# A change to a kernel

A Trainium2 kernel in raw Bass. Each change is traced through the code before it is run; then its result is given, and at the end why.

## The inputs

From the reference program:

~~~python
kernel_name = 'mk_flamingo_gated_d2_seqx_r4_3807a4'
~~~

The reference program's inputs, by name, type and shape:

~~~text
x: float32 [16, 256, 256]
ctx_1024: float32 [16, 256, 256]
g_xattn: float32 [2]
g_ffn: float32 [2]
L0_xattn_Wq: float32 [256, 256]
L0_xattn_bq: float32 [256]
L0_xattn_Wk: float32 [256, 256]
L0_xattn_bk: float32 [256]
L0_xattn_Wv: float32 [256, 256]
L0_xattn_bv: float32 [256]
L0_xattn_Wo: float32 [256, 256]
L0_xattn_bo: float32 [256]
L0_ffn_gate_w: float32 [8, 256]
L0_ffn_w1: float32 [8, 256, 896]
L0_ffn_w2: float32 [8, 896, 256]
L0_ffn_w3: float32 [8, 256, 896]
L1_xattn_Wq: float32 [256, 256]
L1_xattn_bq: float32 [256]
L1_xattn_Wk: float32 [256, 256]
L1_xattn_bk: float32 [256]
L1_xattn_Wv: float32 [256, 256]
L1_xattn_bv: float32 [256]
L1_xattn_Wo: float32 [256, 256]
L1_xattn_bo: float32 [256]
L1_ffn_router_weight: float32 [16, 256]
L1_ffn_e_bias: float32 [16]
L1_ffn_gate_w: float32 [16, 128, 256]
L1_ffn_up_w: float32 [16, 128, 256]
L1_ffn_down_w: float32 [16, 256, 128]
L1_ffn_sh_gate_w: float32 [256, 256]
L1_ffn_sh_up_w: float32 [256, 256]
L1_ffn_sh_down_w: float32 [256, 256]
~~~

## The kernel

This version passes the check below. Parts that the changes do not touch are left out, as marked.

~~~python
import math
from contextlib import ExitStack
import numpy as np
import concourse.bass as bass
from concourse import mybir
F32 = mybir.dt.float32
I32 = mybir.dt.int32
F16 = mybir.dt.float16
U32 = mybir.dt.uint32
ACT = mybir.ActivationFunctionType
ALU = mybir.AluOpType
AX = mybir.AxisListType
P = 128
D = 256
KT = D // P
B, S = 16, 256
TT = S // P
NT = B * TT
CAP = 80
RT = 8
RG = NT // RT
# ... lines 22 to 24 left out
G = H // GH
EPS = 1e-5
TILES1 = RT * 4 + 16
ROUTED = TILES1 * P
# ... lines 29 to 35 stand in the diff
GATHER_AT = {-3: (2, 3), -2: (4, 5), -1: (6, 7), 0: (8,), 1: (9,), 2: (10,), 3: (11,), 4: (12,), 5: (13,), 6: (14,), 7: (15,)}
COMBINE_AT = {-2: (2, 3), -1: (4, 5), 0: (6, 7), 1: (8,), 2: (9,), 3: (10,), 4: (11,), 5: (12,), 6: (13,), 7: (14,), 8: (15,)}
SCALE_AT = {-2: (1, 4, 6), 0: (2, 4, 6), 4: (3, 2, 3), 8: (4, 2, 3)}
def flamingo_kernel(nc, a, out):
    def sb(name, shape, dt):
        return nc.alloc_sbuf_tensor(name, shape, dt)
    sem = nc.alloc_semaphore
# ... lines 43 to 57 left out
    psum = nc.alloc_psum_tensor("ps", [P, 8, 512], F32)
    gidx = sb("gather_row", [P, NT, 2], U32)
    gw = sb("gather_weight", [P, NT, 2], F32)
# ... lines 61 to 76 left out
    routed = [nc.dram_tensor(f"routed{b}", (ROUTED, 2 * D), F16, kind="Internal").ap() for b in range(RG)]
# ... lines 78 to 96 left out
    got = [sem(f"g_gathered{u}") for u in range(NB)]
    combined, seq_stats = sem("g_combined"), sem("g_stats")
    in_scaled, scaled = sem("scale_chain_of_attention"), sem("scale_chain_of_experts")
    r_ready, zero_set = sem("r_constants_and_zeros"), sem("zero_set")
    xn_ready, x_hi, x_lo = sem("r_xn_ready"), sem("r_x_hi"), sem("r_x_lo")
# ... lines 102 to 159 left out
    def row_stats(dve, L, m):
        if L == 0:
            dve.wait_ge(x_loaded[m >= 2], 16 if m < 2 else 32)
        else:
            dve.wait_ge(combined, 4 * m + 4)
# ... lines 165 to 172 left out
    def scale_step(dve, L, group, k):
        first, end = SCALE_GROUPS[group]
        if L or group or k:
            dve.wait_ge(in_scaled, SCALE_STEPS * (len(SCALE_GROUPS) * L + group) + k)
        if k == 0:
            dve.wait_ge(seq_stats, 4 * (B * L + end))
        scale_ops(nc.vector, slice(first * TT, end * TT), k).then_inc(in_scaled, 1)
# ... lines 180 to 203 left out
    def route_normalise(act, L, q):
        act.wait_ge(scaled, PAIR_STEPS * (B // 2 * L + q // 2 + 1))
        if q >= 2:
            act.wait_ge(xT_done, B * L + q - 1)
            act.wait_ge(x_lo, B * L + q - 1)
# ... lines 209 to 220 left out
    def route_take(act, L, q, bank):
# ... lines 222 to 224 left out
        if q >= 4 and q % 4 == 0:
            act.wait_ge(lg_done, RG * L + q // 4)
# ... lines 227 to 234 left out
    def route_lower(pool, L, q):
        n, t0 = q // 4, q % 4 * TT
        pool.wait_ge(x_hi, B * L + q + 1)
        pool.tensor_tensor(row_halves[L][:, n % 3, t0:t0 + TT, 1, :], rows_xn[L][:, q % 2, :, :],
                           row_halves[L][:, n % 3, t0:t0 + TT, 0, :], ALU.subtract).then_inc(x_lo, 1)
# ... lines 240 to 317 left out
    def route_scatter(pool, n, j):
        if j == 0:
            pool.wait_ge(r_ready, R_READY)
            pool.wait_ge(idx_ready, n + 1)
            pool.wait_ge(x_lo, 4 * (n + 1))
# ... lines 323 to 325 left out
        pool.indirect_dma_start(disp, bass.IndirectOffsetOnAxis(ap=r_sidx[:, k, n * RT + t:n * RT + t + 1], axis=0),
                                r_xhl[:, n % 3, t, :, :].rearrange("p s d -> p (s d)").bitcast(F32), None,
                                bounds_check=E0 * ROWS0 - 1, oob_is_err=False).then_inc(sent[n % 2], 16)
# ... lines 329 to 331 left out
        last = pool.memset(qT2[:, :, :, :, DH:SLOT], 0.0)
# ... lines 333 to 345 left out
    def setup(v, kT2, qT2, half, later):
# ... lines 347 to 368 left out
        with nc.Block() as block:
            @block.sync
            def _(sp):
# ... lines 372 to 393 left out
                for first, end in ((2, 8), (8, 16)):
                    sp.dma_start(x[:, first * TT:end * TT, :], x_dram[:, first * TT:end * TT, :]).then_inc(x_loaded[1], 16)
# ... lines 396 to 503 left out
    r1_stack = ExitStack()
    E1, K1, NG = 16, 4, 4
    EG = E1 // NG
# ... lines 507 to 518 stand in the diff
                                ("filled", [P, RT], F32), ("tile_no", [P, TILES1], F32), ("digit", [P, QT], F32),
                                ("scores", [P, 2, RT, E1], F32), ("biased", [P, RT, E1], F32),
                                ("pair_max", [P, RT * NG, 2], F32), ("pair_min", [P, RT * NG, 2], F32),
                                ("g1", [P, RT * NG], F32), ("g2", [P, RT * NG], F32), ("g3", [P, RT * NG], F32),
                                ("above", [P, RT, NG, NG], F32), ("equal", [P, RT, NG, NG], F32), ("rank", [P, RT, NG], F32),
                                ("top", [P, RT, 8], F32), ("top_index", [P, RT, 8], U32), ("top_index_f", [P, RT, K1], F32),
                                ("one_hot", [P, RT, K1, E1], F32), ("chosen", [P, RT, E1], F32),
                                ("chosen16", [P, RT, E1], F16), ("picked", [P, RT, K1, E1], F32), ("weight", [P, RT, K1], F32),
# ... lines 527 to 530 left out
            r1[name] = r1_stack.enter_context(nc.sbuf_tensor("r1_" + name, shape, dt))
# ... lines 532 to 547 left out
    def route1_choose(dve, n, part):
        V = nc.vector
        s, sc, oh = r1["scores"][:, n % 2], r1["biased"], r1["one_hot"]
# ... lines 551 to 596 left out
    def route1_place(dve, n, part):
        V = nc.vector
        here = slice(n * RT, (n + 1) * RT)
        pos, tiles, end, first, erow = r1["positions"], r1["tiles"], r1["end"], r1["first"], r1["expert_row"]
# ... lines 601 to 606 left out
            link1(dve, V.tensor_tensor(r1["part"][:, :, :], r1["up_to"][:, :, :],
                                       tiles[:, :].unsqueeze(1).broadcast_to([P, E1, E1]), ALU.mult))
            link1(dve, V.tensor_reduce(end[:, :], r1["part"][:, :, :], AX.X, ALU.add))
# ... lines 610 to 637 left out
            link1(dve, V.tensor_scalar(r1["gather_weight"][:, here, :], tw[:, :, :], SCALE, gate[:, 3:4], ALU.mult, ALU.mult))
# ... lines 639 to 644 left out
    def route1_positions(pe, n, bank):
        pe.wait_ge(m1_ready, n + 1)
        mm, tri, msk = nc.tensor.matmul, r1["tri"], r1["chosen16"]
# ... lines 648 to 652 left out
        for t in range(RT):
            last = mm(psum[:, bank, 256:256 + E1], tri[:, 1, :], msk[:, t, :], start=t == 0, stop=t == RT - 1)
        return last
    def take_positions1(act, n, bank):
        if n:
            act.wait_ge(rows_ready, n)
        nc.scalar.activation(r1["positions"][:, :], psum[:, bank, 128:128 + RT * E1 + E1], ACT.Copy).then_inc(pos1_out, 1)
    def route1_scatter(pool, n, j, halves):
        t, k = j // K1, j % K1
# ... lines 662 to 667 stand in the diff
            return stack.enter_context(nc.sbuf_tensor(f"a{L}_{name}", shape, dt))
        causal_band = L == 1
        SPAN = 3 * P if causal_band else 2 * S
        xin = sb("ctx_in", [P, 2, TT, D], F32)
        xn = sb("xn", [P, 2, TT, D], F32)
        xT = sb("xT", [P, 2, KT, S], F16)
        cT = sb("cT", [P, 2, KT, S], F16)
# ... lines 675 to 679 left out
        K1 = sb("K1", [P, 4, G, S], F16)
# ... lines 681 to 690 left out
        if causal_band:
# ... lines 692 to 697 left out
            rows_xT[1] = sb("rows_xT32", [P, KT, RT * P], F32)
            row_halves[1] = r1["halves"]
# ... lines 700 to 706 stand in the diff
            pool.indirect_dma_start(yb[:, m % NB, t, k, :], None, expert_out,
                                    bass.IndirectOffsetOnAxis(ap=gidx[:, m * TT + t, k:k + 1], axis=0))\
                .then_inc(got[m % NB], 16)
        def combine(dve, m, k):
            if k == 0:
                dve.wait_ge(got[m % NB], 64 * (m // NB + 1))
            else:
                dve.wait_ge(combined, 4 * m + 2)
            for t in range(TT):
                xt = x[:, m * TT + t, :]
                nc.vector.scalar_tensor_tensor(xt, yb[:, m % NB, t, k, :], gw[:, m * TT + t, k:k + 1], xt,
                                               ALU.mult, ALU.add).then_inc(combined, 1)
# ... lines 719 to 746 left out
        def need(eng, name, m, k=0):
            if 0 <= m < B:
                value = (m if name in rope_only else B * L + m) * PER[name] + k + 1
                if waited_for.get((eng, name), 0) < value:
                    waited_for[eng, name] = value
                    eng.wait_ge(asem[name], value)
# ... lines 753 to 771 left out
        with nc.Block() as block:
            @block.sync
            def _(sp):
                def load(m):
                    need(sp, "tc", m - 2)
                    sp.dma_start(xin[:, m % 2, :, :], ctx_dram[m, :, :, :]).then_inc(ctx_in[m % 2], 16)
# ... lines 778 to 805 left out
                for i in range(-3, B):
# ... lines 807 to 820 left out
                    if i + 3 < B:
                        need(sp, "qh", i + 3)
                        need(sp, "ql", i + 3)
# ... lines 824 to 829 stand in the diff
                def input_transposes(m, bank, src, counter):
                    for c in range(KT):
                        for t in range(TT):
                            last = nc.tensor.transpose(psum[:, bank, c * S + t * P:c * S + (t + 1) * P],
                                                       src[:, m % 2, t, c * P:(c + 1) * P], ident32[:, :])
                    last.then_inc(asem[counter], 1)
                def project(t, bank, src, wt, bias, counter):
# ... lines 837 to 846 left out
                def scores_and_maxima(i, s):
# ... lines 848 to 868 left out
                    def score(kt, second):
# ... lines 870 to 877 left out
                        if kt == TT - 1 and second:
                            last.then_inc(asem["sc"], 1)
# ... lines 880 to 1019 left out
            def _(act):
# ... lines 1021 to 1027 left out
                def upper(dst, bank, counter):
                    A(dst, psum[:, bank, :].rearrange("p (c s) -> p c s", c=KT), ACT.Copy).then_inc(asem[counter], 1)
# ... lines 1030 to 1033 left out
                def take(m, k):
                    need(act, "av", m, 2 * k + 1)
                    need(act, "ot", m - 1, 1)
                    A(o[:, 2 * k:2 * k + 2, :], psum[:, 6, :].rearrange("p (g s) -> p g s", g=2), ACT.Copy)\
                     .then_inc(asem["take"], 1)
# ... lines 1039 to 1062 left out
                def route(i, s):
# ... lines 1064 to 1075 left out
                    if i % 4 == 0 and 0 <= n < 2 and s == 3 and L:
                        act.wait_ge(lg_done, RG + n + 1)
                        A(r1["scores"][:, n % 2, :, :], psum[:, 4, 0:RT * E1].rearrange("p (t e) -> p t e", e=E1), ACT.Exp,
                          scale=-1.0).then_inc(sg_ready, 1)
                    if L and s == 3 and i in ROUTE_PLACE and ROUTE_PLACE[i][0] < 2:
                        act.wait_ge(pos_done, RG + ROUTE_PLACE[i][0] + 1)
# ... lines 1082 to 1125 left out
            def _(pool):
# ... lines 1127 to 1139 left out
                def lower_q(m):
                    need(pool, "qh", m)
                    need_slots(pool, "q1", m - 1)
                    first = qT1[:, :, :, :].rearrange("p t h r -> p (t h) r")
                    pool.tensor_tensor(first[:, :, DH:SLOT], qf[:, :, :].rearrange("p t (h d) -> p (t h) d", d=DH),
                                       first[:, :, 0:DH], ALU.subtract).then_inc(asem["ql"], 1)
# ... lines 1146 to 1152 left out
                def route(i, s):
# ... lines 1154 to 1157 left out
                        route_scatter(pool, n, j + s // 2)
                    if L and i in ROUTE_SCATTER1:
                        n, j = ROUTE_SCATTER1[i]
# ... lines 1161 to 1166 stand in the diff
                        if 0 <= i < B and not causal_band:
                            mask(i, s)
                        route(i, s)
# ... lines 1170 to 1187 left out
            def _(dve):
# ... lines 1189 to 1208 left out
                def lower(dst, bank, hi, counter):
                    V.tensor_tensor(dst, psum[:, bank, :].rearrange("p (c s) -> p c s", c=KT), hi, ALU.subtract)\
                     .then_inc(asem[counter], 1)
# ... lines 1212 to 1228 left out
                def normalise(m, t):
                    heads = psum[:, 7, :].rearrange("p (h r) -> p h r", r=SLOT)
                    need(dve, "rd", m, t)
                    V.tensor_tensor(on[:, t, :].rearrange("p (h d) -> p h d", h=H), heads[:, :, 0:DH],
                                    rd[:, t, :].unsqueeze(2).broadcast_to([P, H, DH]), ALU.mult)\
                     .then_inc(asem["on"], 1)
# ... lines 1235 to 1247 left out
                for i in range(-3, B + 3):
                    for s in range(8):
                        x3, x1 = 0 <= i + 3 < B, 0 <= i + 1 < B
                        o1, o2, o3 = 0 <= i - 1 < B, 0 <= i - 2 < B, 0 <= i - 3 < B
                        if s == 3 and o2:
                            need(dve, "y", i - 2)
                            both = x[:, (i - 2) * TT:(i - 1) * TT, :]
# ... lines 1255 to 1315 left out
    x_in = [sem(f"f_x_in{u}") for u in range(3)]
# ... lines 1317 to 1319 left out
    w16 = nc.dram_tensor("experts_f16", (P, 2, 18, 768), F16, kind="Internal").ap()
    def moe0():
        FT = F0 // P
        CH = 256
# ... lines 1324 to 1330 left out
        XB, HB, YB = 3, 4, 2
        wl = w_load
        wh = fb("w_halves", [P, 2, 2, 3, WP0], F16)
# ... lines 1334 to 1338 left out
        ZR = 6
        PIECES = ROUTED // (P * ZR)
# ... lines 1341 to 1343 left out
        E1, WE1 = 18, 768
# ... lines 1345 to 1352 left out
        y_sent = [sem(f"m0f_y_sent{u}") for u in range(YB)]
        zeroed = sem("m0f_zeroed")
        LAST = STEPS * FT
        with nc.Block() as block:
            @block.sync
            def _(sp):
# ... lines 1359 to 1362 left out
                def load(q):
                    if q >= XB:
                        sp.wait_ge(h_done, (q - XB + 1) * FT)
                    if q < RG:
                        sp.wait_ge(sent[q % 2], 256 * (q // 2 + 1))
                    for t in range(CT):
                        r0 = q * CH + t * P
                        sp.dma_start_transpose(xT[:, q % XB, :, t * P:(t + 1) * P], disp[r0:r0 + P, :].bitcast(F16))\
                          .then_inc(x_in[q % XB], 16)
# ... lines 1372 to 1375 left out
                def store_next_layer(e):
                    sp.wait_ge(e_lo, e + 1)
                    sp.dma_start(w16[:, :, e, :], eh[:, e % 2, :, :]).then_inc(e_sent[e % 2], 16)
# ... lines 1379 to 1393 left out
            def _(pool):
# ... lines 1395 to 1403 left out
                for q in range(STEPS):
                    if q < RG * PIECES:
                        r0 = q % PIECES * P * ZR
# ... lines 1407 to 1409 left out
                    pool.dma_start(eo[q * CH:(q + 1) * CH, :].rearrange("(t p) d -> p t d", p=P), y[:, q % YB, :, :])\
                        .then_inc(y_sent[q % YB], 16)
                for u in range(YB):
                    pool.wait_ge(y_sent[u], 16 * (STEPS // YB))
                pool.wait_ge(zeroed, 16 * RG * PIECES)
            @block.tensor
            def _(pe):
                mm = nc.tensor.matmul
                def hidden(v):
                    q, f_ = v // FT, v % FT
                    u = q // NC % 2
                    if f_ == 0:
                        pe.wait_ge(x_in[q % XB], 16 * CT * (q // XB + 1))
# ... lines 1423 to 1434 left out
                def down(v):
# ... lines 1436 to 1440 left out
                    if f_ == 0 and q == 1:
                        pe.wait_ge(pos_read, 2 * RG)
# ... lines 1443 to 1460 left out
            def _(act):
                A = nc.scalar.activation
                def weights(e, m):
# ... lines 1464 to 1466 left out
                    A(wh[:, e % 2, 0, m, :], wl[:, m, :], ACT.Copy).then_inc(w_hi, 1)
# ... lines 1468 to 1482 left out
                for v in range(LAST):
# ... lines 1484 to 1488 left out
                    A(hsb[:, v % 2, :], psum[:, v % HB, 0:CH], ACT.Silu).then_inc(s_done, 1)
# ... lines 1490 to 1496 left out
            def _(dve):
# ... lines 1498 to 1502 left out
                def take(q):
                    dve.wait_ge(d_done, (q + 1) * FT)
                    if q >= YB:
                        dve.wait_ge(y_sent[q % YB], 16 * (q // YB))
                    bank = 4 + 2 * (q % 2)
                    V.tensor_copy(y[:, q % YB, :, :], psum[:, bank:bank + CT, 0:D]).then_inc(y_out, 1)
# ... lines 1509 to 1520 left out
                for v in range(LAST):
# ... lines 1522 to 1531 left out
                    if v % FT == 3 and v >= FT:
                        take(v // FT - 1)
                    if v % (NC * FT) in (FT, 2 * FT, 3 * FT) and v // (NC * FT) + 1 < E0:
                        weights(v // (NC * FT) + 1, v % (NC * FT) // FT - 1)
                take(STEPS - 1)
# ... lines 1537 to 1558 stand in the diff
            return r1["halves"][:, n] if n < 2 else later_halves[:, n - 2]
        hsb = sb("silu", [P, 2, CH], F32)
# ... lines 1561 to 1572 stand in the diff
        t_done, t_out = sem("m1_hidden_turned"), sem("m1_hiddenT_out")
        y_done, y_out, used = sem("m1_y_done"), sem("m1_y_out"), sem("m1_combined")
        y_sent = [sem(f"m1_y_sent{u}") for u in range(YB)]
        stored = sem("stored")
        H0 = CHUNKS0 * FT0
# ... lines 1578 to 1587 stand in the diff
        def unit_of_job(j, i):
            return 2 * j + i if j < JA else U1 + 2 * (j - JA) + i
        def last_unit(l):
            return 2 * l + 1 if l < L0 else U0 + l - L0 if l < L1 else U1 + 2 * (l - L1) + 1
        def gate_and_up(q):
            pair = psum[:, 2 * (q % 2):2 * (q % 2) + 2, :]
            if U0 <= q < U1:
                parts = pair.rearrange("p b (t m f) -> p (b t) m f", t=2, m=2)
                return parts[:, :, 0, :], parts[:, :, 1, :]
            return tuple(pair[:, m, :].rearrange("p (t f) -> p t f", t=QT) for m in range(2))
        def by_tile(t):
            return t.rearrange("p (t f) -> p t f", t=QT)
# ... lines 1600 to 1623 stand in the diff
                    sp.dma_start(eo[r // GROUPS][r0:r0 + CH, :].rearrange("(t p) d -> p t d", p=P), y[:, r % YB, :, :])\
                      .then_inc(y_sent[r % YB], 16)
                def finish(b):
                    sp.wait_ge(used, RT * K1 * (b + 1))
# ... lines 1628 to 1647 stand in the diff
            def _(pool):
                def scatter(b, first, end):
                    if first == 0:
                        pool.wait_ge(rows_ready, b + 1)
                        pool.wait_ge(x_lo, 2 * (b - 1))
                    for j in range(first, end):
                        route1_scatter(pool, b, j, halves(b))
                def gather(b, first, end):
                    if b == 0 and first == 0:
                        pool.wait_ge(x_lo, 4)
                        pool.wait_ge(lg_done, 2)
                    if first == 0:
                        for u in range(YB):
                            pool.wait_ge(y_sent[u], 16 * (b + 1) * GROUPS // YB)
                    for j in range(first, end):
                        t, k = j // K1, j % K1
                        nt = b * RT + t
                        if nt >= GB and k == 0:
                            pool.wait_ge(used, 2 * K1 * ((nt - GB) // 2 + 1))
                        pool.indirect_dma_start(
                            yb[:, nt % GB, k, :], None, eo[b],
                            bass.IndirectOffsetOnAxis(ap=rows[:, nt, k:k + 1], axis=0)).then_inc(got[nt % GB], 16)
# ... lines 1670 to 1680 stand in the diff
                mm = nc.tensor.matmul
                tr = nc.tensor.transpose
                in_bank4 = []
# ... lines 1684 to 1686 left out
                def round_of_xT(n, k):
                    half, c = k // 2, k % 2
                    pe.wait_ge(xn_ready, 2 * (n - 2) + half + 1)
                    bank4_free()
                    in_bank4.append((xT_out, 4 * (n - 2) + k + 1))
                    for t in range(QT):
                        last = tr(psum[:, 4, t * P:(t + 1) * P], xn[:, half * QT + t, c * P:(c + 1) * P], ident32[:, :])
                    last.then_inc(xT_done, 1)
                def router_logits(n):
                    pe.wait_ge(xT_out, 4 * (n - 1))
                    bank4_free()
                    in_bank4.append((sg_ready, n + 1))
                    route1_logits(pe, xT, 4).then_inc(lg_done, 1)
                def positions(n):
                    bank4_free()
                    in_bank4.append((pos1_out, n + 1))
                    route1_positions(pe, n, 4).then_inc(pos_done, 1)
                def rows_in(l):
                    pe.wait_ge(x_in[l % XB], X0[l % XB] + 16 * QT * (l // XB + 1))
                def shared_hidden(j, i):
                    q, l = unit_of_job(j, i), place_of_job(j)
                    rows_in(l)
                    pe.wait_ge(w_in[0], 16)
                    if q >= 2:
                        pe.wait_ge(g_done, H0 + q - 1)
                    for m in range(2):
                        k = 0
# ... lines 1714 to 1721 stand in the diff
                    for half in range(2):
                        if l:
                            pe.wait_ge(y_out, 2 * l - 1 + half)
                        for t in (2 * half, 2 * half + 1):
# ... lines 1726 to 1739 stand in the diff
                    packed = pe.value_load(te[0:1, r // GROUPS, r % GROUPS:r % GROUPS + 1])
                    return [pe.snap((packed >> (4 * t)) & (E1 - 1)) for t in range(QT)]
                def routed_hidden(r, half, experts):
                    q, l = U0 + r, L0 + r
# ... lines 1744 to 1746 left out
                    for t in (2 * half, 2 * half + 1):
                        k = 0
                        for d_ in range(KT):
                            for xs_, ws_ in ((0, 0), (0, 1), (1, 0)):
# ... lines 1751 to 1757 stand in the diff
                        last.then_inc(h_done, 1)
                def turn(r):
# ... lines 1760 to 1762 left out
                    for half in range(2):
                        for t in range(QT):
# ... lines 1765 to 1770 left out
                def routing_piece(r):
                    for n, r0 in PIECES_AT.items():
                        if 1 <= r - r0 <= 4:
                            round_of_xT(n, r - r0 - 1)
                        if r - r0 == 5:
                            router_logits(n)
                        if r - r0 == 8:
# ... lines 1778 to 1797 stand in the diff
                    routed_hidden(r, 0, experts[r])
                    routing_piece(r)
                    if r >= 2:
                        routed_down(r - 2, experts.pop(r - 2))
                    routed_hidden(r, 1, experts[r])
                    if r + 1 < NR:
# ... lines 1804 to 1824 stand in the diff
                def normalise(n, half):
                    if n == 2:
                        act.wait_ge(scaled, SCALED)
                    else:
                        act.wait_ge(xT_done, 2 * half + 2)
                        act.wait_ge(x_lo, half + 1)
                    for t in range(half * QT, (half + 1) * QT):
                        nt = n * RT + t
                        last = A(xn[:, t, :], x[:, nt, :], ACT.Identity, scale=rstd[:, nt:nt + 1], bias=nmr[:, nt:nt + 1])
                    last.then_inc(xn_ready, 1)
                def take(n, k):
                    half, c = k // 2, k % 2
                    if n > 2:
                        act.wait_ge(lg_done, 1)
                    act.wait_ge(xT_done, 4 * (n - 2) + k + 1)
                    A(xT[:, c, half * CH:(half + 1) * CH], psum[:, 4, :], ACT.Copy).then_inc(xT_out, 1)
                def upper(n, half):
                    t0 = half * QT
                    act.wait_ge(xn_ready, 2 * (n - 2) + half + 1)
                    A(halves(n)[:, t0:t0 + QT, 0, :], xn[:, t0:t0 + QT, :], ACT.Copy).then_inc(x_hi, 1)
                def score(n):
                    act.wait_ge(lg_done, n - 1)
                    A(r1["scores"][:, n % 2, :, :], psum[:, 4, 0:RT * E1].rearrange("p (t e) -> p t e", e=E1),
                      ACT.Sigmoid).then_inc(sg_ready, 1)
                def take_positions(n):
                    act.wait_ge(pos_done, n - 1)
                    take_positions1(act, n, 4)
                def silu(q):
                    act.wait_ge(h_done, H0 + q + 1)
                    if q >= 2:
                        act.wait_ge(g_done, H0 + q - 1)
                    A(by_tile(hsb[:, q % 2, :]), gate_and_up(q)[0], ACT.Silu).then_inc(s_done, 1)
                def upper_hidden(q):
                    act.wait_ge(g_done, H0 + q + 1)
                    if U0 <= q < U1:
                        if q >= U0 + 2:
                            act.wait_ge(t_done, q - U0 - 1)
                        A(hm[:, q % 2, 0, :], hp[:, q % 2, :], ACT.Copy).then_inc(hh, 1)
                    else:
                        l = q // 2 if q < U0 else L1 + (q - U1) // 2
                        if l:
                            act.wait_ge(y_done, 2 * l)
                        A(hT[:, q % 2, 0, :], hp[:, q % 2, :], ACT.Copy).then_inc(hh, 1)
                def evict(r):
                    for half in range(2):
                        act.wait_ge(y_done, 2 * (L0 + r) + half + 1)
                        if half == 0 and r >= YB:
                            act.wait_ge(y_sent[r % YB], 16 * (r // YB))
                        A(y[:, r % YB, 2 * half:2 * half + 2, :],
                          psum[:, 6 + half, :].rearrange("p (t d) -> p t d", d=D), ACT.Copy).then_inc(y_out, 1)
                def routing_before(r):
                    for n, r0 in PIECES_AT.items():
                        if 1 <= r - r0 <= 4:
                            take(n, r - r0 - 1)
                        if r - r0 == 5:
                            score(n)
                        if r - r0 == 8:
                            take_positions(n)
                def routing_behind(r):
                    for n, r0 in PIECES_AT.items():
                        if 0 <= r - r0 <= 1:
# ... lines 1886 to 1909 stand in the diff
                    if r:
                        upper_hidden(U0 + r - 1)
                    routing_before(r)
                    if r >= 2:
                        evict(r - 2)
                    routing_behind(r)
                silu(U1)
                silu(U1 + 1)
# ... lines 1918 to 1928 stand in the diff
                    upper_hidden(q + 1)
            @block.vector
            def _(dve):
                V = nc.vector
                def lower(n, half):
                    t0 = half * QT
                    dve.wait_ge(x_hi, 2 * (n - 2) + half + 1)
                    V.tensor_tensor(halves(n)[:, t0:t0 + QT, 1, :], xn[:, t0:t0 + QT, :], halves(n)[:, t0:t0 + QT, 0, :],
                                    ALU.subtract).then_inc(x_lo, 1)
# ... lines 1938 to 1948 left out
                def take_turned(r):
                    dve.wait_ge(t_done, r + 1)
                    dve.wait_ge(y_done, 2 * max(L0, L0 + r - 1))
                    V.tensor_copy(hT[:, r % 2, :, :], turned.rearrange("p (s n) -> p s n", s=2)).then_inc(t_out, 1)
                def combine(pair):
                    for t in range(2):
                        nt = 2 * pair + t
                        dve.wait_ge(got[nt % GB], GOT0 + 16 * K1 * (nt // GB + 1))
                    for k in range(K1):
                        for t in range(2):
                            nt = 2 * pair + t
                            V.scalar_tensor_tensor(x[:, nt, :], yb[:, nt % GB, k, :], gw[:, nt, k:k + 1], x[:, nt, :],
                                                   ALU.mult, ALU.add).then_inc(used, 1)
                        dve.wait_ge(used, 2 * K1 * pair + 2 * (k + 1))
                def add_job(j):
                    l = place_of_job(j)
                    for half in range(2):
                        dve.wait_ge(y_done, 2 * l + half + 1)
                        for t in (2 * half, 2 * half + 1):
                            nt = j * QT + t
                            last = V.scalar_tensor_tensor(x[:, nt, :], psum[:, 6 + half, (t % 2) * D:(t % 2 + 1) * D],
                                                          gate[:, 3:4], x[:, nt, :], ALU.mult, ALU.add)
                        last.then_inc(y_out, 1)
                    dve.wait_ge(y_out, 2 * (l + 1))
                def products_of_job(j):
                    product(unit_of_job(j, 0))
                    product(unit_of_job(j, 1))
                def lowers_of_job(j):
                    lower_hidden(unit_of_job(j, 0))
                    lower_hidden(unit_of_job(j, 1))
                def routing_piece(r):
                    for n, r0 in PIECES_AT.items():
# ... lines 1981 to 1985 left out
                        if r - r0 == 7:
                            route1_choose(dve, n, 2)
                            route1_choose(dve, n, 3)
                            route1_choose(dve, n, 4)
                        if r - r0 == 9:
                            route1_place(dve, n, 0)
                            route1_place(dve, n, 1)
                        if r - r0 == 10:
                            route1_place(dve, n, 2)
                        if r - r0 == 11:
# ... lines 1996 to 2022 stand in the diff
                    if r:
                        product(U0 + r - 1)
                        lower_hidden(U0 + r - 1)
                    routing_piece(r)
# ... lines 2027 to 2041 stand in the diff
    open_route1()
    attention(1)
# ... lines 2044 to 2088 left out
def _layout(inputs):
# ... lines 2090 to 2112 left out
    down = np.concatenate([i["L1_ffn_down_w"], i["L1_ffn_sh_down_w"].reshape(D, 2, P).transpose(1, 0, 2)])
# ... lines 2114 to 2127 left out
~~~

## The check

Each version is built for the chip and then run in the instruction-level simulator with its race detector on. The run must end, and the outputs must be finite and agree with the reference within bounds. A version can fail by a data race, a semaphore race, a deadlock, NaN or inf, wrong values, a read of memory that it has not written, or a refusal by the build. The simulator fills memory that was never written with NaN and refuses most reads of bytes that still belong to an earlier tile.

## Change 1, to the kernel above

~~~diff
--- before.py
+++ after.py
@@ -29,7 +29,7 @@
 EXPERT_ROWS = 8 * B * CAP
 NB = 4
 ROUTE_PLACE = {10: (0, 4), 14: (1, 4), 17: (2, 5)}
-ROUTE_SCATTER1 = {11: (0, 0), 12: (0, 8), 13: (0, 16), 14: (0, 24), 15: (1, 0), 16: (1, 8), 17: (1, 16), 18: (1, 24)}
+ROUTE_SCATTER1 = {11: (0, 0), 12: (0, 8), 13: (0, 16), 14: (0, 24), 15: (1, 0)}
 ROUTED_SEQS = (14, 8)
 ROUTE_SCATTER = {11: (0, 0), 12: (0, 4), 13: (0, 8), 14: (0, 12), 15: (1, 0), 16: (1, 4), 17: (1, 8)}
 SCALE_GROUPS = ((0, 2), (2, 4), (4, 8), (8, 12), (12, 16))
@@ -507,12 +507,13 @@
     QT = 4
     SCALE = 2.5
     GROUPS1 = TILES1 // QT
+    XB1, WE1, ROWS_T = 3, (2 * KT + 2) * P, 2 * KT * QT * P
     sg_ready, m1_ready, pos1_out = sem("r1_scores"), sem("r1_chosen"), sem("r1_positions_out")
     rows_ready, te_ready, r1_chain, ld1 = sem("r1_rows_ready"), sem("r1_tile_experts"), sem("r1_chain"), sem("r1_loaded")
     sent1 = [sem(f"r1_sent{b}") for b in range(RG)]
     r1 = {}
     def open_route1():
-        for name, shape, dt in (("halves", [P, 2, RT, 2, D], F16), ("gather_weight", [P, NT, K1], F32),
+        for name, shape, dt in (("space", [P, XB1 * ROWS_T + 2 * 2 * WE1], F16), ("halves", [P, 2, RT, 2, D], F16), ("gather_weight", [P, NT, K1], F32),
                                 ("routed_row", [P, NT, K1], U32), ("tile_expert", [P, RG, GROUPS1], I32),
                                 ("router", [P, KT, E1], F32), ("e_bias", [P, E1], F32), ("iota", [P, E1], F32),
                                 ("less", [P, NG, NG], F32), ("tri", [P, 2, P], F16), ("up_to", [P, E1, E1], F32),
@@ -662,6 +663,21 @@
         pool.indirect_dma_start(routed[n], bass.IndirectOffsetOnAxis(ap=r1["routed_row"][:, n * RT + t, k:k + 1], axis=0),
                                 halves[:, t, :, :].rearrange("p s d -> p (s d)"), None,
                                 bounds_check=ROUTED - 1, oob_is_err=False).then_inc(sent1[n], 16)
+    w1_in = [sem("m1_shared_weights_in"), sem("m1_routed_weights_in")]
+    def rows_of(place):
+        return r1["space"][:, place % XB1 * ROWS_T:(place % XB1 + 1) * ROWS_T].rearrange("p (a n) -> p a n", a=2 * KT)
+    def shared_weights():
+        return r1["space"][:, XB1 * ROWS_T:].rearrange("p (s e n) -> p s e n", s=2, e=2)
+    def turn_own_rows(sp, place, job, halves):
+        for t in range(QT):
+            sp.dma_start_transpose(rows_of(place)[:, :, t * P:(t + 1) * P],
+                                   halves[:, job % 2 * QT + t, :, :].rearrange("p s d -> p (s d)"))\
+              .then_inc(x_in[place % XB1], 16)
+    def turn_routed_rows(sp, place, r):
+        for t in range(QT):
+            r0 = (r % GROUPS1 * QT + t) * P
+            sp.dma_start_transpose(rows_of(place)[:, :, t * P:(t + 1) * P], routed[r // GROUPS1][r0:r0 + P, :])\
+              .then_inc(x_in[place % XB1], 16)
     def attention(L):
         stack = ExitStack()
         def sb(name, shape, dt):
@@ -700,7 +716,8 @@
         else:
             half = sb("half_above", [P, P], F32)
         if causal_band:
-            yb = sb("gathered", [P, NB, TT, 2, D], F32)
+            yb = r1["space"][:, 0:NB * TT * 2 * D * 2].bitcast(F32)\
+                .rearrange("p (n t k d) -> p n t k d", n=NB, t=TT, k=2)
         def gather(pool, m, t, k):
             if m >= NB and t == 0 and k == 0:
                 pool.wait_ge(combined, 4 * (m - NB + 1))
@@ -824,6 +841,14 @@
                         to_slots(i + 3, qT1, Q1, "q1")
                         if not causal_band:
                             slots_of_k(i + 3)
+                if causal_band:
+                    sp.wait_ge(combined, 4 * B)
+                    sp.dma_start(shared_weights(), w16[:, :, E1:E1 + 2, :]).then_inc(w1_in[0], 16)
+                    sp.wait_ge(x_lo, B + 4)
+                    for j in range(2):
+                        turn_own_rows(sp, j, j, r1["halves"][:, 0])
+                    sp.wait_ge(sent1[0], RT * 4 * 16)
+                    turn_routed_rows(sp, 2, 0)
             @block.tensor
             def _(pe):
                 mm = nc.tensor.matmul
@@ -1161,6 +1186,7 @@
                         if j + s == 0:
                             pool.wait_ge(rows_ready, n + 1)
                             pool.wait_ge(x_lo, B + 4 * (n + 1))
+                        need(pool, "sc", i, s)
                         route1_scatter(pool, n, j + s, r1["halves"][:, n])
                 for i in range(-3, B + 3):
                     for s in range(8):
@@ -1537,22 +1563,21 @@
         f.close()
         r0_stack.close()
     def moe1():
-        NE = E1 + 2
-        WE = (2 * KT + 2) * P
+        WE = WE1
         CH = QT * P
         TILES = TILES1
         ROWS = ROUTED
         GROUPS = GROUPS1
         NR = RG * GROUPS
-        JA, JB = 4, 4
+        JA, JB = 2, 6
         L0, U0 = JA, 2 * JA
         L1, U1 = L0 + NR, U0 + NR
-        XB, YB, GB = 3, 3, 4
+        XB, YB, GB = XB1, 3, 4
         eo = [nc.dram_tensor(f"routed_out{b}", (ROWS, D), F32, kind="Internal").ap() for b in range(RG)]
         stack = ExitStack()
         def sb(name, shape, dt):
             return stack.enter_context(nc.sbuf_tensor("m1_" + name, shape, dt))
-        wh = sb("w_halves", [P, 2, NE, WE], F16)
+        wh, ws = sb("w_halves", [P, 2, E1, WE], F16), shared_weights()
         later_halves = sb("x_halves", [P, 2, RT, 2, D], F16)
         gw, rows, te = r1["gather_weight"], r1["routed_row"], r1["tile_expert"]
         def halves(n):
@@ -1561,12 +1586,11 @@
         hp = sb("hidden", [P, 2, CH], F32)
         hm = sb("hidden_halves", [P, 2, 2, CH], F16)
         hT = sb("hiddenT", [P, 2, 2, CH], F16)
-        xd = sb("rowsT", [P, XB, 2 * KT, CH], F16)
         y = sb("y", [P, YB, QT, D], F32)
         with nc.sbuf_tensor("m1_xn", [P, RT, D], F32) as xn, nc.sbuf_tensor("m1_xT32", [P, KT, RT * P], F32) as xT:
             pass
         yb = sb("gathered", [P, GB, K1, D], F32)
-        w_in = [sem("m1_shared_weights_in"), sem("m1_routed_weights_in")]
+        w_in = w1_in
         xn_ready, xT_done, xT_out = sem("m1_xn_ready"), sem("m1_xT_done"), sem("m1_xT_out")
         x_hi, x_lo = sem("m1_x_hi"), sem("m1_x_lo")
         lg_done, pos_done = sem("m1_logits_done"), sem("m1_positions")
@@ -1578,10 +1602,12 @@
         X0 = [16 * 2 * len(range(u, CHUNKS0, XB)) for u in range(XB)]
         GOT0 = 64 * (B // NB)
         SCALED = 2 * PAIR_STEPS * (B // 2)
-        PIECES_AT = {3: 0}
+        PIECES_AT = {2: -3, 3: 7}
         PER_GROUP = 4
-        PACED = (("scatter", 2, 0), ("scatter", 3, 10), ("gather", 0, 18), ("gather", 1, 28), ("gather", 2, 40))
-        PAIR_AT = {21: 0, 23: 1, 25: 2, 27: 3, 31: 4, 33: 5, 35: 6, 37: 7, 43: 8, 45: 9, 47: 10, 48: 11}
+        PACED = (("scatter", 1, 0, 8, 32), ("scatter", 2, 9, 0, 32), ("gather", 0, 17, 0, 8), ("scatter", 3, 19, 0, 32),
+                 ("gather", 0, 27, 8, 32), ("gather", 1, 33, 0, 32), ("gather", 2, 41, 0, 28))
+        PAIR_AT = {20: 0, 30: 1, 32: 2, 34: 3, 36: 4, 38: 5, 40: 6, 42: 7, 44: 8, 46: 9, 48: 10}
+        COMBINE_BEHIND = {1: 11, 3: 12, 4: 13, 5: 14}
         turned = psum[:, 4, :].bitcast(F16)
         def place_of_job(j):
             return j if j < JA else L1 + j - JA
@@ -1600,24 +1626,20 @@
         with nc.Block() as block:
             @block.sync
             def _(sp):
-                sp.dma_start(wh[:, :, E1:NE, :], w16[:, :, E1:NE, :]).then_inc(w_in[0], 16)
                 def load(l):
                     u = l % XB
                     if l >= XB:
                         sp.wait_ge(h_done, H0 + last_unit(l - XB) + 1)
-                    for t in range(QT):
-                        if l < L0 or l >= L1:
-                            j = l if l < L0 else JA + l - L1
-                            if t == 0 and j >= JA:
-                                sp.wait_ge(x_lo, j - JA + 1)
-                            src = halves(j // 2)[:, j % 2 * QT + t, :, :].rearrange("p s d -> p (s d)")
-                        else:
-                            r = l - L0
-                            if t == 0 and r % GROUPS == 0:
-                                sp.wait_ge(sent1[r // GROUPS], RT * K1 * 16)
-                            r0 = (r % GROUPS * QT + t) * P
-                            src = routed[r // GROUPS][r0:r0 + P, :]
-                        sp.dma_start_transpose(xd[:, u, :, t * P:(t + 1) * P], src).then_inc(x_in[u], 16)
+                    if l >= L1:
+                        j = JA + l - L1
+                        if j >= 4:
+                            sp.wait_ge(x_lo, j - 3)
+                        turn_own_rows(sp, l, j, halves(j // 2))
+                    else:
+                        r = l - L0
+                        if r % GROUPS == 0:
+                            sp.wait_ge(sent1[r // GROUPS], RT * K1 * 16)
+                        turn_routed_rows(sp, l, r)
                 def store(r):
                     sp.wait_ge(y_out, 2 * (L0 + r + 1))
                     r0 = r % GROUPS * CH
@@ -1628,20 +1650,15 @@
                     sp.wait_ge(y_out, 2 * (place_of_job(2 * b + 1) + 1))
                     sp.dma_start(out_dram[:, b * RT:(b + 1) * RT, :], x[:, b * RT:(b + 1) * RT, :]).then_inc(stored, 16)
                 LAG = L0 + XB + 2
-                for l in range(XB):
-                    load(l)
                 for c in range(4):
                     sp.dma_start(wh[:, :, c * 4:(c + 1) * 4, :], w16[:, :, c * 4:(c + 1) * 4, :]).then_inc(w_in[1], 16)
-                for l in range(XB, NR + LAG):
-                    if l < L1 + JB:
-                        load(l)
-                    if l >= LAG:
+                for l in range(XB, L1 + JB):
+                    load(l)
+                    if 0 <= l - LAG < NR:
                         store(l - LAG)
                     if l == 35:
                         finish(0)
-                    if l == 45:
-                        finish(1)
-                for b in range(2, RG):
+                for b in range(1, RG):
                     finish(b)
                 sp.wait_ge(stored, 16 * RG)
             @block.gpsimd
@@ -1670,11 +1687,12 @@
                 OPS = RT * K1
                 for r in range(NR):
                     pool.wait_ge(h_done, H0 + U0 + r)
-                    for what, b, begin in PACED:
-                        first, end = (r - begin) * PER_GROUP, (r - begin + 1) * PER_GROUP
-                        if 0 <= first < OPS:
+                    for what, b, begin, first, end in PACED:
+                        j = first + (r - begin) * PER_GROUP
+                        if first <= j < end:
                             what_of = scatter if what == "scatter" else gather
-                            what_of(b, first, min(end, OPS))
+                            what_of(b, j, min(j + PER_GROUP, end))
+                gather(2, 28, OPS)
                 gather(3, 0, OPS)
             @block.tensor
             def _(pe):
@@ -1714,8 +1732,8 @@
                         for d_ in range(KT):
                             for ws_, xs_ in ((0, 0), (0, 1), (1, 0)):
                                 w0 = (m * KT + d_) * P
-                                last = mm(psum[:, 2 * i + m, :], wh[:, ws_, E1 + i, w0:w0 + P],
-                                          xd[:, l % XB, xs_ * KT + d_, :], start=k == 0, stop=k == 5)
+                                last = mm(psum[:, 2 * i + m, :], ws[:, ws_, i, w0:w0 + P],
+                                          rows_of(l)[:, xs_ * KT + d_, :], start=k == 0, stop=k == 5)
                                 k += 1
                     last.then_inc(h_done, 1)
                 def down(l, products):
@@ -1726,14 +1744,15 @@
                             k, total = 0, 3 * len(products)
                             for u, experts in products:
                                 for hs_, ws_ in ((0, 0), (0, 1), (1, 0)):
-                                    w2 = wh[:, ws_, bass.ds(experts[t], 1), 2 * KT * P:WE].rearrange("p a n -> p (a n)")
+                                    w2 = ws[:, ws_, experts[t], 2 * KT * P:WE] if isinstance(experts[t], int) else \
+                                        wh[:, ws_, bass.ds(experts[t], 1), 2 * KT * P:WE].rearrange("p a n -> p (a n)")
                                     last = mm(psum[:, 6 + half, (t % 2) * D:(t % 2 + 1) * D],
                                               hT[:, u, hs_, t * P:(t + 1) * P], w2, start=k == 0, stop=k == total - 1)
                                     k += 1
                         last.then_inc(y_done, 1)
                 def shared_down(j):
                     pe.wait_ge(hl, H0 + unit_of_job(j, 1) + 1)
-                    down(place_of_job(j), [(i, [E1 + i] * QT) for i in range(2)])
+                    down(place_of_job(j), [(i, [i] * QT) for i in range(2)])
                 def experts_of(r):
                     if r % GROUPS == 0 and r // GROUPS >= 2:
                         pe.wait_ge(te_ready, r // GROUPS + 1)
@@ -1751,7 +1770,7 @@
                                 both = wh[:, ws_, bass.ds(experts[t], 1), 0:2 * KT * P]\
                                     .rearrange("p a (m c n) -> p (a m) c n", m=2, c=KT)[:, :, d_, :]
                                 last = mm(psum[:, 2 * (q % 2) + half, t % 2 * 2 * P:(t % 2 + 1) * 2 * P],
-                                          xd[:, l % XB, xs_ * KT + d_, t * P:(t + 1) * P], both,
+                                          rows_of(l)[:, xs_ * KT + d_, t * P:(t + 1) * P], both,
                                           start=k == 0, stop=k == 5)
                                 k += 1
                     if half:
@@ -1778,20 +1797,12 @@
                             positions(n)
                 shared_hidden(0, 0)
                 shared_hidden(0, 1)
-                for k in range(4):
-                    round_of_xT(2, k)
-                router_logits(2)
+                routing_piece(-2)
+                shared_hidden(1, 0)
+                routing_piece(-1)
+                shared_hidden(1, 1)
                 shared_down(0)
-                shared_hidden(1, 0)
-                shared_hidden(1, 1)
                 shared_down(1)
-                shared_hidden(2, 0)
-                shared_hidden(2, 1)
-                positions(2)
-                shared_down(2)
-                shared_hidden(3, 0)
-                shared_hidden(3, 1)
-                shared_down(3)
                 pe.wait_ge(w_in[1], 64)
                 experts = {0: experts_of(0)}
                 for r in range(NR):
@@ -1804,21 +1815,19 @@
                         experts[r + 1] = experts_of(r + 1)
                     if r >= 1:
                         turn(r - 1)
-                shared_hidden(4, 0)
+                shared_hidden(JA, 0)
                 routed_down(NR - 2, experts[NR - 2])
-                shared_hidden(4, 1)
+                shared_hidden(JA, 1)
                 turn(NR - 1)
-                shared_hidden(5, 0)
+                shared_hidden(JA + 1, 0)
                 routed_down(NR - 1, experts[NR - 1])
-                shared_hidden(5, 1)
-                shared_down(4)
-                shared_hidden(6, 0)
-                shared_hidden(6, 1)
-                shared_down(5)
-                shared_hidden(7, 0)
-                shared_hidden(7, 1)
-                shared_down(6)
-                shared_down(7)
+                shared_hidden(JA + 1, 1)
+                shared_down(JA)
+                for j in range(JA + 2, JA + JB):
+                    shared_hidden(j, 0)
+                    shared_hidden(j, 1)
+                    shared_down(j - 1)
+                shared_down(JA + JB - 1)
             @block.scalar
             def _(act):
                 A = nc.scalar.activation
@@ -1886,24 +1895,19 @@
                             normalise(n, r - r0)
                         if 2 <= r - r0 <= 3:
                             upper(n, r - r0 - 2)
-                normalise(2, 0)
-                normalise(2, 1)
                 silu(0)
                 silu(1)
-                for k in range(4):
-                    take(2, k)
-                upper(2, 0)
-                upper(2, 1)
-                score(2)
                 upper_hidden(0)
                 upper_hidden(1)
-                for j in (1, 2, 3):
-                    for i in range(2):
-                        silu(2 * j + i)
-                    if j == 2:
-                        take_positions(2)
-                    for i in range(2):
-                        upper_hidden(2 * j + i)
+                routing_behind(-3)
+                routing_behind(-2)
+                silu(2)
+                routing_before(-2)
+                routing_behind(-1)
+                silu(3)
+                routing_before(-1)
+                upper_hidden(2)
+                upper_hidden(3)
                 for r in range(NR + 1):
                     if r:
                         silu(U0 + r - 1)
@@ -1918,11 +1922,7 @@
                 evict(NR - 1)
                 upper_hidden(U1)
                 upper_hidden(U1 + 1)
-                silu(U1 + 2)
-                silu(U1 + 3)
-                upper_hidden(U1 + 2)
-                upper_hidden(U1 + 3)
-                for q in (U1 + 4, U1 + 6):
+                for q in range(U1 + 2, U1 + 2 * JB, 2):
                     silu(q)
                     silu(q + 1)
                     upper_hidden(q)
@@ -1996,27 +1996,11 @@
                             route1_place(dve, n, 3)
                             route1_place(dve, n, 4)
                 products_of_job(0)
-                lower(2, 0)
-                lower(2, 1)
                 lowers_of_job(0)
-                for part in range(3):
-                    route1_choose(dve, 2, part)
                 products_of_job(1)
                 add_job(0)
                 lowers_of_job(1)
-                for part in range(3, 5):
-                    route1_choose(dve, 2, part)
                 add_job(1)
-                products_of_job(2)
-                lowers_of_job(2)
-                for part in range(2):
-                    route1_place(dve, 2, part)
-                add_job(2)
-                products_of_job(3)
-                lowers_of_job(3)
-                for part in range(2, 5):
-                    route1_place(dve, 2, part)
-                add_job(3)
                 for r in range(NR + 1):
                     if r >= 2:
                         take_turned(r - 2)
@@ -2027,15 +2011,16 @@
                     if r in PAIR_AT:
                         combine(PAIR_AT[r])
                 take_turned(NR - 1)
-                products_of_job(4)
-                lowers_of_job(4)
-                for j in (5, 6, 7):
+                products_of_job(JA)
+                lowers_of_job(JA)
+                for j in range(JA + 1, JA + JB):
                     products_of_job(j)
                     add_job(j - 1)
                     lowers_of_job(j)
-                add_job(7)
-                for pair in range(12, 16):
-                    combine(pair)
+                    if j - JA in COMBINE_BEHIND:
+                        combine(COMBINE_BEHIND[j - JA])
+                add_job(JA + JB - 1)
+                combine(15)
         stack.close()
     attention(0)
     moe0()
~~~

### Trace

1. Diff in order.
 - ROUTE_SCATTER1 loses i=16..18.
 - `space` is added to r1, with XB1, WE1, ROWS_T, w1_in, rows_of, shared_weights and two turn helpers.
 - Attention's yb becomes a view of `space`.
 - SP gains a prefetch tail in attention(1). Pool gains `need(pool, "sc", i, s)`.
 - moe1: wh shrinks to 16 experts, ws is new, xd goes, JA/JB become 2/6, and PIECES_AT, PACED, PAIR_AT and COMBINE_BEHIND change.
 - SP load/store loop, PE, ACT and DVE prologues and tails are rewritten.

2. Shapes. ROWS_T = 2·2·4·128 = 2048 and WE1 = 6·128 = 768. `space` holds 3·2048 + 4·768 = 9216 fp16, 18432 bytes. yb takes 4·2·2·256·2 = 8192 fp16, bitcast to 4096 fp32 as (4,2,2,256). It lies inside. The weights start at 6144 and view as (2,2,768), matching `w16[:, :, E1:E1+2, :]` with the outer E1 = 16. `ws[..., 512:768]` is 256 wide. Shared experts are ints i, so the isinstance branch is taken.

3. Space. moe1: +18432, wh −6144, xd −12288, net 0. Attention(1): +18432 −16384 = +2048 bytes. The total cannot be formed; growth is small.

4. Does the prefetch overwrite yb while it is read? All three row slots and the weights overlap yb. `sp.wait_ge(combined, 4 * B)` = 64; combine increments TT=2 per (m,k), 4 per m, 64 over 16 m. Only the last combine meets it, and each combine follows its gathers through `got`. Closed by that wait.

5. Sources of the prefetch. `x_lo >= B+4` = 20 is the fourth layer-1 lower: group 0, tiles 0..7, and each lower waited x_hi. Jobs 0 and 1 read exactly those. `sent1[0] >= 512` is 32 scatters of 16, all in i=11..14. routed[0] is complete. The moe0 end waits for w16 are left out. x_in gets 64 per slot above X0, which is what rows_in expects for l=0,1,2. `w_in = w1_in` keeps the 16.

6. Pool's new wait. i is 11..15, inside 0..B-1, k=s. PER is left out; the counter is raised once per score slot. PE's score at (i,s) consumes queries prepared slots earlier, and no printed PE wait there needs the scatter behind this wait. No cycle appears.

7. Scatter of group 1. Attention now does j=0..7, PACED does (1, begin 0, 8..32): r=0..5. scatter's own waits are skipped as first≠0, but Pool already waited rows_ready 2 and x_lo B+8 at i=15. The sources r1["halves"][:,1] and index rows persist. SP needs sent1[1]=512 at l=14 (r=12); Pool is done after r=5.

8. SP loop. l runs 3..55, L1=50. load(3) waits H0+2, load(5) waits H0+5. LAG=7 gives stores 0..47 at l=7..54, complete. Own rows: l=50,51 use halves(1); j=4..7 wait m1 x_lo 1..4.

9. Prologue by hand. PE: hidden(0,0), (0,1), round(2,0), hidden(1,0), round(2,1), hidden(1,1), down 0, down 1. ACT: silu 0,1, upper 0,1, normalise(2,0), (2,1), silu 2, take(2,0), upper(2,0), silu 3, take(2,1), upper_hidden 2,3. round(2,0) waits xn_ready 1, raised before silu 2; silu 2 waits hidden(1,0), issued after the round; round(2,1) waits the take behind silu 2. Acyclic. DVE: add_job(0) waits down 0, which needs only hl of units 0 and 1. upper_hidden(2) waits y_done 2, also down 0.

10. Piece 2 on DVE. No routing_piece runs before r=0. If lower began at r−r0=2 it would be lost at r=−1. The deciding lines 1981 to 1985 are left out. With ACT's upper(2,0) at −1 and upper(2,1) at 0, a lower at offsets 3 and 4 fits. The printed lines show choose 2..4 at 7 (r=4), place at 9..11 (r=6..8), PE positions at 8 (r=5): all reached. Scatter 2 at r=9 waits rows_ready 3 and x_lo 2.

11. Piece 3, r0=7: rounds at r=8..11, logits 12, positions 15, place to 18. normalise(3,half) waits xT_done 2·half+2 and x_lo, so xn is not overwritten early. Scatter 3 at 19..26 precedes load of r=36. The yb gathers alias xn and xT; gather(0) at r=17 waits x_lo 4 and lg_done 2.

12. Gathers and combines. gather 0: j=0..7 at r=17,18; 8..31 at 27..32; gather 1 at 33..40; gather 2 at 41..47 to j=28. Pair 0 at 20. nt=4 (r=29) needs used 8; nt=6 (r=31) needs pair 1 (DVE 30), fed by r=27,28; nt=8 (33) needs pair 2 (32), fed by 29,30. Middle: nt=16 (41) needs pair 6 (40). Last: nt=22 (47) needs pair 9 (46); nt=24 needs pair 10 (48). Pairs 11..14 follow j=3,5,6,7 and 15 ends: all sixteen covered. The y_sent waits are 64, 128, 192, 256.

13. Does finish(0) at l=35 hang? It waits used ≥ 32, pair 3, at DVE r=34, while load(36) (r=34 rows) stands behind it. DVE r=34 needs product 33, whose rows are load(35), already issued; silu 33 and upper_hidden 33 precede evict(32), which alone needs store 29. evict(31) needs store 28, issued before finish. take_turned(32) needs PE turn at r=33. Pool's nt 6,7 are at r=31,32. It clears.

14. Tail. combine(12) after j=5 needs store 47 at l=54, behind load(54), which waits job 3's hidden, already passed. nt=28 needs pair 12, nt=30 pair 13, both earlier than their readers. ACT covers U1..U1+11; PE downs run 2..7 once each. x updates stay on DVE with the waits on used and y_out between them, as the Trainium skill's Vector page asks for same-engine reads after writes.

15. Transposes: the printed ones are all issued from SP, one stream, so the DMA page's corruption case between streams does not arise.

16. Weighing: no fault follows from a printed line. The riskiest new access is the prefetch over yb's bytes, closed by `sp.wait_ge(combined, 4 * B)`. What remains is the hidden lower offset and 2 KiB of growth in attention. The forecast is a pass.

Verdict before the run: it passes the check (chance of passing: 80 in 100).

### Result

The version passed the check.

## Why change 1 passed

A near version deadlocked:

~~~text
DeadlockException: Deadlock detected!
simulate(): machine quiescent with 5 timeline(s) still parked — deadlock:
  Core 0: PE is stuck at I-36676 (EventSemaphore, just before kernel.py:1736): f_x_in1 (Sem212) is 1568 and must be >= 1632. Everything found on this core that adds to it has run; SP I-25281 (DmaTransposeAnt, kernel.py:673) is the last in program order.
  Core 0: DVE is stuck at I-38330 (EventSemaphore, just before kernel.py:1943): f_silu (Sem215) is 342 and must be >= 343. ACT I-37425 (Activation, kernel.py:1866) would add 1, but comes 1 instruction after I-37424, where ACT is stuck; 1 more instruction would add to it.
[cut]
~~~

From that version to this one:

~~~diff
--- before.py
+++ after.py
@@ -1653,8 +1653,7 @@
                 for c in range(4):
                     sp.dma_start(wh[:, :, c * 4:(c + 1) * 4, :], w16[:, :, c * 4:(c + 1) * 4, :]).then_inc(w_in[1], 16)
-                for l in range(XB, NR + LAG):
-                    if l < L1 + JB:
-                        load(l)
-                    if l >= LAG:
+                for l in range(XB, L1 + JB):
+                    load(l)
+                    if 0 <= l - LAG < NR:
                         store(l - LAG)
                     if l == 35:
~~~

The place that could most easily break is the upper bound of SP's load loop. `JA, JB = 2, 6` gives L0 = 2, NR = 48, L1 = 50, `L1 + JB` = 56 and LAG = 7. Job 7 stands at place 55, so SP must issue `load(55)`. `for l in range(XB, L1 + JB):` does, and `if 0 <= l - LAG < NR:` keeps stores at 0..47.

The near version loops over `range(XB, NR + LAG)`, whose last l is 54. Its `if l < L1 + JB` cannot restore place 55. The message shows this. PE is stuck on `f_x_in1` at 1568 with 1632 required, and every SP increment has run. Slot 55 % 3 = 1 needs X0 + 16·4·19 = X0 + 1216, so X0 is 416, and the missing 64 is one load of four transposes. DVE's wait on `f_silu` then follows from ACT standing behind PE.

The kernel before the change used the same bound safely. With JA = JB = 4, L1 + JB was 56 and NR + LAG was 57, so place 55 was reached.

The rule comes from the code and the message: a wait needs all its increments to be issued.

On a chip. No chip run of this version is shown, and a pass in the simulator leaves that open.

The trace in hindsight. Step 8 decides it: "l runs 3..55", with stores 0..47 at l=7..54, is exactly where the near version differs. It does not say that job 7 depends on l = 55, and step 16 names the yb prefetch as riskiest instead. Recounting the combine total 64, the slot and pair schedules, the `finish(0)` path and the tail finds the same values. Step 6 rested on unprinted PER and preparation lines, and step 10 on the unprinted offset of `lower`. The pass settles both for the simulator, along with the 2048 bytes of growth in step 3.

To carry over. When a change alters a pipeline's lag and the count of tail jobs, compute the last index of the merged load/store loop for each of the two, and match the last load to the final consumer's semaphore target.
